# A change to a kernel

A Trainium2 kernel in Tile. Each change is traced through the code before it is run; then its result is given, and at the end why.

## The inputs

The reference program's inputs, by name, type and shape:

~~~text
x: float32 [128, 128, 256]
adj: float32 [128, 128, 128]
L0_gnn_w_se: float32 [3, 256]
L0_gnn_b_se: float32 [3]
L0_gnn_conv1_w: float32 [256, 256, 1]
L0_gnn_bn1_g: float32 [256]
L0_gnn_bn1_b: float32 [256]
L0_gnn_bn1_m: float32 [256]
L0_gnn_bn1_v: float32 [256]
L0_gnn_conv2_w: float32 [256, 256, 17]
L0_gnn_bn2_g: float32 [256]
L0_gnn_bn2_b: float32 [256]
L0_gnn_bn2_m: float32 [256]
L0_gnn_bn2_v: float32 [256]
L0_gnn_w_msg: float32 [256, 256]
L0_gnn_b_msg: float32 [256]
L0_gnn_w_ih: float32 [768, 512]
L0_gnn_b_ih: float32 [768]
L0_gnn_w_hh: float32 [768, 256]
L0_gnn_b_hh: float32 [768]
L1_gnn_W1: float32 [5, 256, 512]
L1_gnn_b1: float32 [5, 512]
L1_gnn_W2: float32 [5, 512, 256]
L1_gnn_b2: float32 [5, 256]
L1_gnn_fusion_w: float32 [5]
~~~

## The kernel

This version passes the check below.

~~~python
from contextlib import ExitStack
import concourse.bass as bass
import concourse.tile as tile
from concourse import mybir
from concourse.masks import make_identity
from concourse._compat import with_exitstack
F32 = mybir.dt.float32
AF = mybir.ActivationFunctionType
ALU = mybir.AluOpType
AX = mybir.AxisListType
P = 128
EPS = 1e-5
KW = 17
PAD = 8
BB = 4
HG = 64
OUTW = 64
LW = 80
NP_ = LW // 2
WCH = 64
NR = 2 * LW - P
PARTS = [32, 32, 32, 24, 8]
NN = 25
HID = 512
GROUPS = [
    (25, [(0, 25)]),
    (9, [(0, 9)]),
    (7, [(0, 1), (9, 6)]),
    (6, [(6, 3), (12, 3)]),
    (6, [(3, 3), (9, 3)]),
]
def _packs(size, s):
    k = -(-size * s // (P // s * s))
    b = [j * size // k for j in range(k + 1)]
    return [(b[j], b[j + 1] - b[j]) for j in range(k)]
def _chunks(size):
    out, n = [], 513
    for g, (s, _) in enumerate(GROUPS):
        for b0, nb in _packs(size, s):
            if n + nb * s > 512:
                out.append([])
                n = 0
            out[-1].append((g, b0, nb))
            n += nb * s
    return out
V_BN1, V_BN2, V_IH, V_HH, V_B1, V_B2 = 0, 8, 16, 22, 28, 48
NV = 58
STOP = object()
@with_exitstack
def gnn_kernel(ctx: ExitStack, tc: tile.TileContext, io, out: bass.AP):
    nc = tc.nc
    x, adjT = io["x"], io["adjT"]
    B, N, D = x.shape
    C = D // P
    NBLK = B // BB
    T = BB * N
    NBH = HG // BB
    NH = B // HG
    cst = ctx.enter_context(tc.tile_pool(name="cst", bufs=1))
    front = ExitStack()
    hc = front.enter_context(tc.tile_pool(name="hc", bufs=1))
    dram = ctx.enter_context(tc.tile_pool(name="dram", bufs=1, space=bass.MemoryType.DRAM))
    psum = ctx.enter_context(tc.tile_pool(name="psum", bufs=8, space=bass.MemoryType.PSUM))
    def bank():
        return psum.tile([P, 512], F32, tag="bank", name="bank")
    def row(name, n):
        return bass.AP(tensor=io[name].tensor, offset=io[name].offset, ap=[[0, P], [1, n]])
    gt = hc.tile([P, LW], F32)
    nc.sync.dma_start(gt, io["gt"])
    vec = cst.tile([P, NV], F32)
    nc.sync.dma_start(vec, io["vec"])
    fd = hc.tile([P, 2 * LW], F32)
    nc.sync.dma_start(fd, io["fd"])
    idm = cst.tile([P, N], F32)
    nc.sync.dma_start(idm, io["idm"])
    wc1 = hc.tile([P, C, D], F32)
    nc.sync.dma_start(wc1, io["wc1"].rearrange("(c p) o -> p c o", p=P))
    ident = cst.tile([P, P], F32)
    make_identity(nc, ident)
    mhalf = cst.tile([P, BB], F32)
    nc.gpsimd.memset(mhalf, -0.5)
    bn = cst.tile([P, 2, 2, C], F32)
    for j, v0 in enumerate((V_BN1, V_BN2)):
        g, b, m, v = (vec[:, v0 + 2 * q:v0 + 2 * q + 2] for q in range(4))
        sc, sh = bn[:, j, 0, :], bn[:, j, 1, :]
        ve = cst.tile([P, C], F32, name=f"bnve{j}")
        nc.vector.tensor_scalar(ve, v, EPS, None, op0=ALU.add)
        rs = cst.tile([P, C], F32, name=f"bnrs{j}")
        nc.gpsimd.tensor_tensor(rs, ve, mhalf[:, :C], op=ALU.pow)
        nc.vector.tensor_mul(sc, g, rs)
        nc.vector.tensor_mul(ve, m, sc)
        nc.vector.tensor_sub(sh, b, ve)
    sc2, sh2 = bn[:, 1, 0, :], bn[:, 1, 1, :]
    bnb = hc.tile([P, 2 * C, P], F32)
    nc.vector.tensor_copy(bnb, bn[:, 0].rearrange("p q c -> p (q c)")[:, :, None].to_broadcast([P, 2 * C, P]))
    psb = bank()
    for q in range(2 * C):
        nc.tensor.matmul(psb[:, q * P:(q + 1) * P], bnb[:, q, :], ident, start=True, stop=True)
    bnr = hc.tile([P, 2, D], F32)
    nc.scalar.copy(bnr.rearrange("p q d -> p (q d)"), psb)
    sh1 = bnr[:, 1, :]
    nc.vector.tensor_mul(wc1, wc1, bnr[:, 0:1, :].to_broadcast([P, C, D]))
    brz = cst.tile([P, 4], F32)
    nc.vector.tensor_add(brz, vec[:, V_IH:V_IH + 4], vec[:, V_HH:V_HH + 4])
    wms = cst.tile([P, C, D + 3], F32)
    bms = cst.tile([P, D + 3], F32)
    wih = cst.tile([P, 2 * C, 3 * D], F32)
    whh = cst.tile([P, C, 3 * D], F32)
    fw = cst.tile([P, 5], F32)
    def layernorm(wk, dst, src, n):
        st = wk.tile([P, BB, 6], F32, tag="st", name="st", bufs=2)
        mv = wk.tile([P, BB, 2], F32, tag="mv", name="mv", bufs=2)
        for b in range(BB):
            nc.vector.bn_stats(st[:n, b, :], src[:n, b, :])
            nc.vector.bn_aggr(mv[:n, b, :], st[:n, b, :])
        ve = wk.tile([P, BB], F32, tag="ve", name="ve", bufs=2)
        nc.vector.tensor_scalar(ve[:n], mv[:n, :, 1], EPS, None, op0=ALU.add)
        rs = wk.tile([P, BB], F32, tag="rs", name="rs", bufs=2)
        nc.gpsimd.tensor_tensor(rs[:n], ve[:n], mhalf[:n, :BB], op=ALU.pow)
        for b in range(BB):
            nc.vector.tensor_scalar(dst[:n, b, :], src[:n, b, :], mv[:n, b, 0:1], rs[:n, b:b + 1],
                                    op0=ALU.subtract, op1=ALU.mult)
    htd = [dram.tile([P, C, T], F32, tag=f"ht{i}", name=f"htd{i}") for i in range(NBLK)]
    vd = dram.tile([C, D // WCH, P, LW, WCH], F32, tag="vd", name="vd")
    yd = [dram.tile([HG, 2, LW, D], F32, tag=f"yd{h}", name=f"yd{h}") for h in range(NH)]
    def weight_spectra(pool, c, q):
        w2 = pool.tile([P, WCH // 4, P], F32, tag="w2", name="w2", bufs=2)
        nc.sync.dma_start(w2, io["w2t"][:, c, q])
        sp = pool.tile([P, LW, WCH], F32, tag="sp", name="sp", bufs=2)
        for t in range(WCH // 16):
            ps = [bank() for _ in range(4)]
            for j in range(4):
                for r in range(4):
                    nc.tensor.matmul(ps[r][:, j * LW:(j + 1) * LW], w2[32 * r:32 * r + KW, 4 * t + j, :],
                                     gt[32 * r:32 * r + KW, :], start=True, stop=True)
            for r in range(4):
                o0 = t * 16 + 4 * r
                dst, s = sp[:, :, o0:o0 + 4], ps[r][:, :4 * LW].rearrange("p (j d) -> p d j", j=4)
                if r % 2:
                    nc.vector.tensor_copy(dst, s)
                else:
                    nc.scalar.copy(dst, s)
            yield
        nc.sync.dma_start(vd[c, q], sp)
    def head(wk, X, i):
        ln = wk.tile([P, BB, D], F32, tag="ln", name="ln", bufs=3)
        nc.sync.dma_start(ln, x[i * BB:(i + 1) * BB].rearrange("b n d -> n b d"))
        layernorm(wk, ln, ln, P)
        ht = wk.tile([P, C, T], F32, tag="ht", name="ht", bufs=2)
        for c in range(C):
            ps = bank()
            for b in range(BB):
                nc.tensor.transpose(ps[:, b * N:(b + 1) * N], ln[:, b, c * P:(c + 1) * P], ident)
            nc.scalar.activation(ht[:, c, :], ps, AF.Relu)
        nc.scalar.dma_start(htd[i], ht)
        h1 = wk.tile([P, BB, D], F32, tag="h1", name="h1", bufs=2)
        for h in range(BB // 2):
            ps = bank()
            pv = ps.rearrange("p (b d) -> p b d", b=2)
            for bb in range(2):
                b = 2 * h + bb
                for c in range(C):
                    nc.tensor.matmul(pv[:, bb, :], ht[:, c, b * N:(b + 1) * N], wc1[:, c, :],
                                     start=c == 0, stop=c == C - 1)
            hv = h1[:, 2 * h:2 * h + 2, :]
            nc.vector.tensor_tensor(hv, pv, sh1[:, None, :].to_broadcast([P, 2, D]), op=ALU.add)
            nc.scalar.activation(hv, hv, AF.Relu)
        yield
        g0 = (i * BB) % HG
        for c in range(C):
            xv = X[:, c].rearrange("p a k (w g) -> p (a k) w g", w=2)
            for h in range(BB // 2):
                ps = bank()
                for bb in range(2):
                    nc.tensor.matmul(ps[:, bb * 2 * LW:(bb + 1) * 2 * LW], h1[:, 2 * h + bb, c * P:(c + 1) * P], fd,
                                     start=True, stop=True)
                s = ps[:, :4 * LW].rearrange("p (g w d) -> p d w g", g=2, w=2)
                dst = xv[:, :, :, g0 + 2 * h:g0 + 2 * h + 2]
                for w in range(2):
                    if h:
                        nc.vector.tensor_copy(dst[:, :, w], s[:, :, w])
                    else:
                        nc.scalar.copy(dst[:, :, w], s[:, :, w])
        yield
    def heads(wk, X, h, between=None):
        todo = None
        for i in range(h * NBH, (h + 1) * NBH):
            nxt = head(wk, X, i)
            next(nxt)
            if between:
                between()
            if todo:
                next(todo)
            todo = nxt
        next(todo)
    def spectral(bp, X, h):
        for p0 in range(0, NP_, 4):
            ys = bp.tile([P, 4, 2, D], F32, tag="ys", name="ys", bufs=2)
            for p in range(p0, p0 + 4):
                if p % 2 == 0:
                    v = bp.tile([P, C, D // WCH, 4, WCH], F32, tag="v", name="v", bufs=3)
                    for c in range(C):
                        nc.sync.dma_start(v[:, c], vd[c, :, :, 2 * p:2 * p + 4, :].rearrange("q i d o -> i q d o"))
                vr, vi = v[:, :, :, 2 * (p % 2), :], v[:, :, :, 2 * (p % 2) + 1, :]
                a, d = X[:, :, p, 0, :], X[:, :, p, 1, :]
                y = ys[:, p - p0]
                ps = bank()
                if p == 0:
                    for k, (u, w) in enumerate(((a, vr), (d, vi))):
                        for c in range(C):
                            nc.tensor.matmul(ps[:, k * D:(k + 1) * D], u[:, c], w[:, c], start=c == 0, stop=c == C - 1)
                    nc.scalar.copy(y.rearrange("p k o -> p (k o)"), ps)
                    continue
                s = bp.tile([P, C, P], F32, tag="s", name="s", bufs=2)
                nc.vector.scalar_tensor_tensor(s, a, -2.0, d, op0=ALU.mult, op1=ALU.subtract)
                vs = bp.tile([P, C, D // WCH, WCH], F32, tag="vs", name="vs", bufs=3)
                nc.gpsimd.tensor_tensor(vs, vr, vi, op=ALU.add)
                p1 = bank()
                for c in range(C):
                    nc.tensor.matmul(p1[:, :D], a[:, c], vs[:, c], start=c == 0, stop=c == C - 1)
                k1 = bp.tile([P, D], F32, tag="k1", name="k1", bufs=2)
                nc.scalar.copy(k1, p1[:, :D])
                for k, (u, w) in enumerate(((s, vi), (d, vr))):
                    for c in range(C):
                        nc.tensor.matmul(ps[:, k * D:(k + 1) * D], u[:, c], w[:, c], start=c == 0, stop=c == C - 1)
                nc.vector.tensor_tensor(y, ps.rearrange("p (k o) -> p k o", k=2),
                                        k1[:, None, :].to_broadcast([P, 2, D]), op=ALU.add)
            for w in range(2):
                nc.scalar.dma_start(yd[h][:, w, 2 * p0:2 * p0 + 8, :].rearrange("g d o -> g (d o)"),
                                    ys[w * HG:(w + 1) * HG].rearrange("p a k o -> p (a k o)"))
    sw = [cst.tile([P, n, 3, P], F32, name=f"sw{k}") for k, n in enumerate((3, 3, 2))]
    def gate_blocks(k):
        w, c0 = (whh, 0) if k == 2 else (wih, 2 * k)
        v = w[:, c0:c0 + 2, :].rearrange("p c (g q m) -> p c g q m", g=3, q=2)[:, :, :2 if k == 2 else 3]
        return v[:, 0, :, 0], v[:, 1, :, 0], v[:, 0, :, 1], v[:, 1, :, 1]
    def gate_weights():
        tt = nc.gpsimd.tensor_tensor
        for k in range(3):
            a11, a12, a21, a22 = gate_blocks(k)
            s2, s3, s4 = (sw[k][:, :, j] for j in range(3))
            tt(s3, a11, a21, op=ALU.subtract)
            tt(a21, a21, a22, op=ALU.add)
            tt(s2, a21, a11, op=ALU.subtract)
            tt(s4, a12, s2, op=ALU.subtract)
    with front as es:
        xp = es.enter_context(tc.tile_pool(name="xp", bufs=1))
        hk = es.enter_context(tc.tile_pool(name="hk", bufs=1))
        X = xp.tile([P, C, NP_, 2, P], F32)
        with ExitStack() as ws:
            wp = ws.enter_context(tc.tile_pool(name="wp", bufs=1))
            spectra = [weight_spectra(wp, c, q) for c in range(C) for q in range(D // WCH)]
            def some_spectra():
                for _ in range(4):
                    while spectra and next(spectra[0], STOP) is STOP:
                        spectra.pop(0)
            heads(hk, X, 0, some_spectra)
            while spectra:
                some_spectra()
        bp = es.enter_context(tc.tile_pool(name="bp", bufs=1))
        nc.sync.dma_start(wms, io["wms"].rearrange("(c p) o -> p c o", p=P))
        nc.sync.dma_start(bms, row("bms", D + 3))
        nc.sync.dma_start(fw, row("fw", 5))
        nc.sync.dma_start(wih, io["wih"].rearrange("(c p) o -> p c o", p=P))
        nc.sync.dma_start(whh, io["whh"].rearrange("(c p) o -> p c o", p=P))
        spectral(bp, X, 0)
        gate_weights()
        for h in range(1, NH):
            heads(hk, X, h)
            spectral(bp, X, h)
    wk = ctx.enter_context(tc.tile_pool(name="wk", bufs=1))
    l1 = ctx.enter_context(tc.tile_pool(name="l1", bufs=2))
    loaded, hts = {}, {}
    def load(i):
        h, g0 = divmod(i * BB, HG)
        ht = wk.tile([P, C, T], F32, tag="ht", name="ht", bufs=3)
        nc.sync.dma_start(ht, htd[i])
        at = wk.tile([P, BB, N], F32, tag="at", name="at", bufs=2)
        nc.sync.dma_start(at, adjT[i * BB:(i + 1) * BB].rearrange("b m n -> m b n"))
        y = yd[h].rearrange("g w d o -> g (w d) o")[g0:g0 + BB]
        ym = wk.tile([P, BB, D], F32, tag="ym", name="ym", bufs=2)
        nc.sync.dma_start(ym, y[:, :P, :].rearrange("g r o -> r g o"))
        yr = wk.tile([P, D], F32, tag="yr", name="yr", bufs=2)
        for b in range(BB):
            nc.sync.dma_start(yr[b * NR:(b + 1) * NR, :], y[b, P:, :])
        loaded[i] = at, ym, yr
        hts[i] = ht
    idr = wk.tile([P, T], F32)
    nc.sync.dma_start(idr, io["idr"])
    lr = wk.tile([P, 2, BB, 32], F32)
    nc.gpsimd.memset(lr, 0.0)
    nc.gpsimd.memset(lr[:, 0, :, 3:4], -1.0)
    nc.gpsimd.memset(lr[:, 1, :, 4:5], 1.0)
    fmx = cst.tile([P, 1], F32)
    nc.vector.reduce_max(fmx, fw, axis=AX.X)
    fsb = cst.tile([P, 5], F32)
    nc.vector.tensor_scalar(fsb, fw, fmx, None, op0=ALU.subtract)
    fex = cst.tile([P, 5], F32)
    nc.scalar.activation(fex, fsb, AF.Exp)
    fsm = cst.tile([P, 1], F32)
    nc.vector.reduce_sum(fsm, fex, axis=AX.X)
    frc = cst.tile([P, 1], F32)
    nc.vector.reciprocal(frc, fsm)
    nw = cst.tile([P, 5], F32)
    nc.vector.tensor_scalar(nw, fex, frc, None, op0=ALU.mult)
    nb2 = cst.tile([P, 5, C], F32)
    nc.vector.tensor_mul(nb2, vec[:, V_B2:V_B2 + 5 * C].rearrange("p (g c) -> p g c", c=C),
                         nw[:, :, None].to_broadcast([P, 5, C]))
    bmask = {}
    for s in [s for s, _ in GROUPS] + [32]:
        if s in bmask:
            continue
        nb = P // s
        bm = cst.tile([P, nb], F32, name=f"bm{s}")
        nc.gpsimd.memset(bm, 1.0)
        nc.gpsimd.affine_select(out=bm, in_=bm, compare_op=ALU.is_ge, fill=0.0, base=0,
                                pattern=[[-s, nb]], channel_multiplier=1)
        nc.gpsimd.affine_select(out=bm, in_=bm, compare_op=ALU.is_ge, fill=0.0, base=s - 1,
                                pattern=[[s, nb]], channel_multiplier=-1)
        bmask[s] = bm
    A_s, xcs, xns, ts, msgs, outs, lrs, xts = ({} for _ in range(8))
    def conv_out(i):
        ht = hts[i]
        _, ym, yr = loaded[i]
        xc = wk.tile([P, C, T], F32, tag="xc", name="xc", bufs=2)
        for o in range(C):
            ps = bank()
            nc.tensor.matmul(ps, yr[:, o * P:(o + 1) * P], idr, start=True, stop=False)
            for b in range(BB):
                nc.tensor.matmul(ps[:, b * N:(b + 1) * N], ym[:, b, o * P:(o + 1) * P], idm,
                                 start=False, stop=b == BB - 1)
            u = wk.tile([P, T], F32, tag="el", name="u", bufs=2)
            nc.vector.scalar_tensor_tensor(u, ps, sc2[:, o:o + 1], ht[:, o, :], op0=ALU.mult, op1=ALU.add)
            nc.scalar.activation(xc[:, o, :], u, AF.Relu, bias=sh2[:, o:o + 1])
            yield
        xcs[i] = xc
    def messages(i):
        ht = hts[i]
        msg = wk.tile([P, BB, D], F32, tag="msg", name="msg", bufs=1)
        for b in range(BB):
            ps = bank()
            for c in range(C):
                nc.tensor.matmul(ps[:, :D + 3], ht[:, c, b * N:(b + 1) * N], wms[:, c, :], start=c == 0, stop=c == C - 1)
            nc.vector.tensor_tensor(msg[:, b, :], ps[:, :D], bms[:, :D], op=ALU.add)
            nc.vector.tensor_tensor(lr[:, 1, b, 0:3], ps[:, D:D + 3], bms[:, D:], op=ALU.add)
            if b % 2:
                nc.scalar.activation(msg[:, b - 1:b + 1, :], msg[:, b - 1:b + 1, :], AF.Relu)
                if b == 1:
                    yield
        msgs[i] = msg
        sv = lr[:, 1, :, 0:3]
        nc.vector.tensor_scalar(lr[:, 0, :, 0:3], sv, 2.0, None, op0=ALU.mult)
        s2 = wk.tile([P, BB, 3], F32, tag="sse", name="sse", bufs=2)
        nc.vector.tensor_mul(s2, sv, sv)
        nc.vector.reduce_sum(lr[:, 1, :, 3:4], s2, axis=AX.X)
        nc.vector.tensor_scalar(lr[:, 0, :, 4:5], lr[:, 1, :, 3:4], -1.0, None, op0=ALU.mult)
        yield
    def edge_terms(i):
        ps = bank()
        for k in range(2):
            nc.tensor.transpose(ps[:, k * P:(k + 1) * P], lr[:, k].rearrange("p b r -> p (b r)"), ident)
        lt = wk.tile([P, P], F32, tag="lt", name="lt", bufs=2)
        nc.scalar.copy(lt, ps[:, :P])
        rt = wk.tile([P, BB, N], F32, tag="rt", name="rt", bufs=1)
        nc.vector.tensor_tensor(rt, ps[:, None, P:2 * P].to_broadcast([P, BB, N]),
                                bmask[32][:, :, None].to_broadcast([P, BB, N]), op=ALU.mult)
        lrs[i] = lt, rt
    def edges(i):
        at, _, _ = loaded.pop(i)
        lt, rt = lrs.pop(i)
        pd = bank()
        nc.tensor.matmul(pd, lt, rt.rearrange("p b n -> p (b n)"), start=True, stop=True)
        e = wk.tile([P, BB, N], F32, tag="e", name="e", bufs=1)
        nc.scalar.activation(e.rearrange("p b n -> p (b n)"), pd, AF.Exp)
        nc.vector.tensor_mul(e, e, at)
        A_s[i] = e
    def x_nmp(i):
        e, msg = A_s.pop(i), msgs.pop(i)
        xn = wk.tile([P, C, T], F32, tag="xn", name="xn", bufs=2)
        for c in range(C):
            ps = bank()
            for b in range(BB):
                nc.tensor.matmul(ps[:, b * N:(b + 1) * N], msg[:, b, c * P:(c + 1) * P], e[:, b, :],
                                 start=True, stop=True)
            if c:
                nc.vector.tensor_copy(xn[:, c, :], ps)
            else:
                nc.scalar.copy(xn[:, c, :], ps)
            yield
        xns[i] = xn
    H = T // 2
    def quarters(d):
        return d[:, 0, :H], d[:, 0, H:], d[:, 1, :H], d[:, 1, H:]
    def gate_inputs(i):
        tt = []
        for k, (d, eng) in enumerate(((xcs[i], nc.gpsimd), (xns[i], nc.vector), (hts[i], nc.gpsimd))):
            t = wk.tile([P, 4, H], F32, tag=f"t{k}", name=f"t{k}")
            b11, b12, b21, b22 = quarters(d)
            eng.tensor_tensor(t[:, 0], b12, b11, op=ALU.subtract)
            eng.tensor_tensor(t[:, 1], b22, t[:, 0], op=ALU.subtract)
            eng.tensor_tensor(t[:, 2], b22, b12, op=ALU.subtract)
            eng.tensor_tensor(t[:, 3], t[:, 1], b21, op=ALU.subtract)
            tt.append(t)
        ts[i] = tt
    def gates(i, between, nxt):
        ht, ins, tt = hts.pop(i), (xcs.pop(i), xns.pop(i)), ts.pop(i)
        ins = ins + (ht,)
        def small(name):
            return wk.tile([P, H], F32, tag=name, name=name, bufs=2)
        def unit(g, pairs, dst, order, hook=None):
            got = {}
            for j in order:
                ps = bank()[:, :H]
                for n, k in enumerate(pairs):
                    a11, a12, s1, a22 = (v[:, g] for v in gate_blocks(k))
                    s2, s3, s4 = (sw[k][:, g, m] for m in range(3))
                    b11, b12, b21, b22 = quarters(ins[k])
                    t1, t2, t3, t4 = (tt[k][:, m] for m in range(4))
                    w, d = ((a11, b11), (a12, b21), (s4, b22), (a22, t4), (s1, t1), (s2, t2), (s3, t3))[j - 1]
                    nc.tensor.matmul(ps, w, d, start=n == 0, stop=n == len(pairs) - 1)
                if j == 1:
                    got["m1"] = small("m1")
                    nc.scalar.copy(got["m1"], ps)
                elif j == 2:
                    nc.vector.tensor_tensor(dst[:, 0, :H], ps, got["m1"], op=ALU.add)
                elif j == 6:
                    got["u2"] = small("u2")
                    nc.vector.tensor_tensor(got["u2"], ps, got["m1"], op=ALU.add)
                elif j == 5:
                    got["m5"] = small("m5")
                    nc.scalar.copy(got["m5"], ps)
                    got["u4"] = small("u4")
                    nc.gpsimd.tensor_tensor(got["u4"], got["u2"], got["m5"], op=ALU.add)
                elif j == 3:
                    nc.vector.tensor_tensor(dst[:, 0, H:], ps, got["u4"], op=ALU.add)
                elif j == 7:
                    got["u3"] = small("u3")
                    nc.vector.tensor_tensor(got["u3"], ps, got["u2"], op=ALU.add)
                    nc.gpsimd.tensor_tensor(dst[:, 1, H:], got["u3"], got["m5"], op=ALU.add)
                else:
                    nc.vector.tensor_tensor(dst[:, 1, :H], got["u3"], ps, op=ALU.subtract)
                    if hook:
                        hook()
                count[0] += 1
                if count[0] % 2 == 0:
                    between()
        count = [0]
        o = wk.tile([P, C, T], F32, tag="o", name="o", bufs=2)
        r = o
        unit(0, (2, 0, 1), r, (1, 2, 6, 5, 3, 7, 4))
        for q in range(C):
            nc.scalar.activation(r[:, q, :], r[:, q, :], AF.Sigmoid, bias=brz[:, q:q + 1])
        phs = []
        for q in range(C):
            ps = bank()
            for c in range(C):
                col = 2 * D + q * P
                nc.tensor.matmul(ps, whh[:, c, col:col + P], ht[:, c, :], start=c == 0, stop=c == C - 1)
            phs.append(ps)
        between()
        for q in range(C):
            nc.vector.scalar_tensor_tensor(r[:, q, :], phs[q], vec[:, V_HH + 4 + q:V_HH + 5 + q], r[:, q, :],
                                           op0=ALU.add, op1=ALU.mult)
        nn = wk.tile([P, C, T], F32, tag="nn", name="nn", bufs=1)
        unit(2, (0, 1), nn, (1, 2, 6, 5, 3, 7, 4))
        for q in range(C):
            nc.vector.tensor_add(nn[:, q, :], nn[:, q, :], r[:, q, :])
            nc.scalar.activation(nn[:, q, :], nn[:, q, :], AF.Tanh, bias=vec[:, V_IH + 4 + q:V_IH + 5 + q])
        z = wk.tile([P, C, T], F32, tag="z", name="z", bufs=1)
        unit(1, (2, 0, 1), z, (1, 6, 5, 7, 4, 2, 3), nxt)
        for q in range(C):
            nc.vector.tensor_sub(o[:, q, :], ht[:, q, :], nn[:, q, :])
        for q in range(C):
            nc.scalar.activation(z[:, q, :], z[:, q, :], AF.Sigmoid, bias=brz[:, 2 + q:3 + q])
            nc.vector.tensor_mul(o[:, q, :], o[:, q, :], z[:, q, :])
            nc.vector.tensor_add(o[:, q, :], o[:, q, :], nn[:, q, :])
        outs[i] = o
    def back(i):
        xt, o = xts.pop(i), outs.pop(i)
        for h in range(BB // 2):
            ps = bank()
            pv = ps.rearrange("p (b d) -> p b d", b=2)
            for bb in range(2):
                b = 2 * h + bb
                for c in range(C):
                    nc.tensor.transpose(pv[:, bb, c * P:(c + 1) * P], o[:, c, b * N:(b + 1) * N], ident)
            nc.vector.tensor_add(xt[:, 2 * h:2 * h + 2, :], pv, xt[:, 2 * h:2 * h + 2, :])
        k, b0 = where[i]
        for g, (s, runs) in enumerate(GROUPS):
            at = 0
            dst = xg[k][g][b0 * s:(b0 + BB) * s, :].rearrange("(b m) d -> m b d", b=BB)
            for r0, rn in runs:
                nc.sync.dma_start(dst[at:at + rn], xt[r0:r0 + rn])
                at += rn
        nc.sync.dma_start(out[i * BB:(i + 1) * BB, NN:, :].rearrange("b n d -> n b d"), xt[NN:, :, :])
    xg = [[dram.tile([size * s, D], F32, tag=f"xg{k}_{g}", name=f"xg{k}_{g}") for g, (s, _) in enumerate(GROUPS)]
          for k, size in enumerate(PARTS)]
    first_of = [sum(PARTS[:k]) for k in range(len(PARTS) + 1)]
    where = [next((k, i * BB - first_of[k]) for k in range(len(PARTS)) if i * BB < first_of[k + 1])
             for i in range(NBLK)]
    def pack_load(k, g, b0, nb):
        s = GROUPS[g][0]
        n = nb * s
        adj = l1.tile([P, NN], F32, tag="adj", name="adj", bufs=6)
        r0 = (first_of[k] + b0) * s
        nc.sync.dma_start(adj[:n, :s], io[f"adj{g}"][r0:r0 + n, :])
        hg = l1.tile([P, D], F32, tag="hg", name="hg", bufs=6)
        nc.sync.dma_start(hg[:n], xg[k][g][b0 * s:b0 * s + n, :])
        return adj, hg
    def pack_rows(g, nb, adj, hg):
        s = GROUPS[g][0]
        n = nb * s
        deg = l1.tile([P, 5], F32, tag="deg", name="deg", bufs=4)
        st = l1.tile([P, 6], F32, tag="st", name="st", bufs=4)
        pw = l1.tile([P, 4], F32, tag="pw", name="pw", bufs=4)
        nc.vector.reduce_sum(deg[:n, 0:1], adj[:n, :s], axis=AX.X)
        nc.vector.tensor_scalar(deg[:n, 0:1], deg[:n, 0:1], 1.0, None, op0=ALU.add)
        nc.vector.tensor_scalar(deg[:n, 1:2], deg[:n, 0:1], 0.0, None, op0=ALU.is_equal)
        nc.vector.tensor_add(pw[:n, 0:1], deg[:n, 0:1], deg[:n, 1:2])
        nc.vector.bn_stats(st[:n], hg[:n])
        nc.vector.bn_aggr(deg[:n, 2:4], st[:n])
        nc.vector.tensor_scalar(pw[:n, 1:2], deg[:n, 3:4], EPS, None, op0=ALU.add)
        nc.gpsimd.tensor_tensor(pw[:n, 2:4], pw[:n, 0:2], mhalf[:n, 0:2], op=ALU.pow)
        dinv = deg[:n, 4:5]
        nc.vector.tensor_sub(dinv, pw[:n, 2:3], deg[:n, 1:2])
        nc.vector.tensor_scalar(hg[:n], hg[:n], deg[:n, 2:3], pw[:n, 3:4], op0=ALU.subtract, op1=ALU.mult)
        nc.scalar.activation(hg[:n], hg[:n], AF.Relu)
        bd = l1.tile([P, P], F32, tag="bd", name="bd", bufs=3)
        nc.vector.scalar_tensor_tensor(
            bd[:n, :n].rearrange("p (b m) -> p b m", b=nb), adj[:n, None, :s].to_broadcast([n, nb, s]), dinv,
            bmask[s][:n, :nb, None].to_broadcast([n, nb, s]), op0=ALU.mult, op1=ALU.mult)
        nc.vector.scalar_tensor_tensor(bd[:n, :n], ident[:n, :n], dinv, bd[:n, :n], op0=ALU.mult, op1=ALU.add)
        return hg, bd, dinv
    def pack_adj(n, hg, bd, dinv):
        pt = bank()
        nc.tensor.transpose(pt[:n, :n], bd[:n, :n], ident[:n, :n])
        nt = l1.tile([P, P], F32, tag="nt", name="nt", bufs=9)
        nc.vector.tensor_scalar(nt[:n, :n], pt[:n, :n], dinv, None, op0=ALU.mult)
        return hg, nt
    def layer1(k):
        size = PARTS[k]
        tag = "f" if size > 8 else f"f{size}"
        f = l1.tile([P, C, size if size <= 8 else max(PARTS), NN], F32, tag=tag, name=tag, bufs=1 if size > 8 else 2)
        chunks = _chunks(size)
        packs = [p for c in chunks for p in c]
        loads, rows, ready, late = {}, {}, {}, []
        w1s, w2s = {}, {}
        def weights(ws, name, key, bufs, shape, ahead):
            while len(ws) < min(len(GROUPS), ahead):
                g = len(ws)
                ws[g] = l1.tile(shape, F32, tag=name, name=name, bufs=bufs)
                nc.sync.dma_start(ws[g], io[key][g].rearrange("(c p) o -> p c o", p=P))
        def weights1(ahead):
            weights(w1s, "w1", "w1", 2, [P, C, HID], ahead)
        def weights2(ahead):
            weights(w2s, "w2", "w2", 3, [P, HID // P, D], ahead)
        def prepare(j):
            if 0 <= j + 5 < len(packs):
                loads[j + 5] = pack_load(k, *packs[j + 5])
            if 0 <= j + 3 < len(packs):
                g, _, nb = packs[j + 3]
                rows[j + 3] = pack_rows(g, nb, *loads.pop(j + 3))
            if 0 <= j + 1 < len(packs):
                g, _, nb = packs[j + 1]
                ready[j + 1] = pack_adj(nb * GROUPS[g][0], *rows.pop(j + 1))
        def last(g, b0, nb, s2, nt):
            s, runs = GROUPS[g]
            n = nb * s
            po = bank()
            for c in range(C):
                nc.tensor.matmul(po[:, c * P:c * P + n], s2[:n, c * P:(c + 1) * P], nt[:n, :n], start=True, stop=True)
            og = None if g == 0 else l1.tile([P, C, P], F32, tag="og", name="og", bufs=2)
            for c in range(C):
                dst = og[:, c, :n] if g else f[:, c, b0:b0 + nb, :].rearrange("p b m -> p (b m)")
                nc.scalar.activation(dst, po[:, c * P:c * P + n], AF.Relu, bias=nb2[:, g, c:c + 1], scale=nw[:, g:g + 1])
            if g:
                at = 0
                ov = og[:, :, :n].rearrange("p c (b m) -> p c b m", b=nb)
                for r0, rn in runs:
                    for c in range(C):
                        fv = f[:, c, b0:b0 + nb, r0:r0 + rn]
                        nc.vector.tensor_add(fv, fv, ov[:, c, :, at:at + rn])
                    at += rn
        for j in (-5, -4):
            prepare(j)
        weights1(1)
        weights2(1)
        for _ in range(8):
            yield
        for j in (-3, -2, -1):
            prepare(j)
            yield
        j = 0
        for chunk in chunks:
            ax = l1.tile([P, C, 512], F32, tag="ax", name="ax", bufs=2)
            work, segs, at = [], {}, 0
            for g, b0, nb in chunk:
                n = nb * GROUPS[g][0]
                prepare(j)
                hg, nt = ready.pop(j)
                j += 1
                ps = bank()
                for c in range(C):
                    nc.tensor.matmul(ps[:, c * P:c * P + n], hg[:n, c * P:(c + 1) * P], nt[:n, :n], start=True, stop=True)
                nc.vector.tensor_copy(ax[:, :, at:at + n], ps[:, :C * P].rearrange("p (c m) -> p c m", c=C)[:, :, :n])
                work.append((g, b0, nb, nt, at))
                segs[g] = (segs[g][0] if g in segs else at, at + n)
                at += n
                if late:
                    last(*late.pop(0))
                yield
            hh = l1.tile([P, HID // P, 512], F32, tag="hh", name="hh", bufs=1)
            for g, (m0, m1) in segs.items():
                weights1(g + 2)
                weights2(g + 2)
                m = m1 - m0
                per = 2 if m <= 256 else 1
                for q0 in range(0, HID // P, per):
                    ps = bank()
                    pv = ps.rearrange("p (q m) -> p q m", q=per)[:, :, :m]
                    for q in range(q0, q0 + per):
                        for c in range(C):
                            nc.tensor.matmul(pv[:, q - q0, :], w1s[g][:, c, q * P:(q + 1) * P], ax[:, c, m0:m1],
                                             start=c == 0, stop=c == C - 1)
                    for q in range(q0, q0 + per):
                        b1 = vec[:, V_B1 + 4 * g + q:V_B1 + 4 * g + q + 1]
                        if q % 2:
                            nc.vector.tensor_scalar(hh[:, q, m0:m1], pv[:, q - q0, :], b1, 0.0, op0=ALU.add, op1=ALU.max)
                        else:
                            nc.scalar.activation(hh[:, q, m0:m1], pv[:, q - q0, :], AF.Relu, bias=b1)
                    if late:
                        last(*late.pop(0))
                    yield
            for g, b0, nb, nt, at in work:
                n = nb * GROUPS[g][0]
                ps = bank()
                for q in range(HID // P):
                    nc.tensor.matmul(ps[:n, :D], hh[:, q, at:at + n], w2s[g][:, q, :], start=q == 0, stop=q == HID // P - 1)
                s2 = l1.tile([P, D], F32, tag="s2", name="s2", bufs=3)
                nc.scalar.copy(s2[:n, :], ps[:n, :D])
                if late:
                    last(*late.pop(0))
                late.append((g, b0, nb, s2, nt))
                yield
        while late:
            last(*late.pop(0))
            yield
        n = BB * NN
        for b0 in range(0, size, BB):
            x1 = l1.tile([P, D], F32, tag="x1", name="x1", bufs=3)
            nc.sync.dma_start(x1[:n], xg[k][0][b0 * NN:b0 * NN + n, :])
            ps = bank()
            for c in range(C):
                nc.tensor.transpose(ps[:n, c * P:(c + 1) * P], f[:, c, b0:b0 + BB, :].rearrange("p b m -> p (b m)"), ident)
            nc.vector.tensor_add(x1[:n], x1[:n], ps[:n, :D])
            for b in range(BB):
                nc.sync.dma_start(out[first_of[k] + b0 + b, :NN, :], x1[b * NN:(b + 1) * NN, :])
            yield
    def before_gates(i):
        yield from messages(i)
        inverse = conv_out(i)
        next(inverse)
        yield
        edge_terms(i)
        for _ in inverse:
            yield
        edges(i)
        yield
        yield from x_nmp(i)
    def after_gates(i):
        back(i)
        yield
    load(0)
    load(1)
    for _ in before_gates(0):
        pass
    gate_inputs(0)
    layer1s = []
    for i in range(NBLK):
        first = []
        if i + 1 < NBLK:
            first.append(before_gates(i + 1))
        if i:
            first.append(after_gates(i - 1))
        def step():
            for q, k in ((first, 1), (layer1s, 2 if i * BB > first_of[-3] else 1)):
                for _ in range(k):
                    while q and next(q[0], STOP) is STOP:
                        q.pop(0)
        if i + 2 < NBLK:
            load(i + 2)
        xts[i] = wk.tile([P, BB, D], F32, tag="xt", name="xt", bufs=2)
        nc.sync.dma_start(xts[i], x[i * BB:(i + 1) * BB].rearrange("b n d -> n b d"))
        def nxt():
            while first:
                step()
            if i + 1 < NBLK:
                gate_inputs(i + 1)
        gates(i, step, nxt)
        for k in range(len(PARTS)):
            if i * BB == first_of[k + 1]:
                layer1s.append(layer1(k))
    for _ in after_gates(NBLK - 1):
        pass
    layer1s.append(layer1(len(PARTS) - 1))
    next(layer1s[-1])
    while layer1s:
        step()
def _spectral_constants():
    import numpy as np
    f = np.arange(1, NP_)
    def rows(t):
        t = np.asarray(t)
        c = np.cos(2 * np.pi * np.outer(np.arange(NP_ + 1), t) / LW)
        s = np.sin(2 * np.pi * np.outer(np.arange(NP_ + 1), t) / LW)
        return c, s
    gt = np.zeros((P, NP_, 2))
    fd = np.zeros((P, 2, NP_, 2))
    inv = np.zeros((2, NP_, 2, P))
    c, s = rows(np.arange(KW))
    for r in range(4):
        k = slice(32 * r, 32 * r + KW)
        gt[k, 0, 0], gt[k, 0, 1] = c[0], c[NP_]
        gt[k, 1:, 0], gt[k, 1:, 1] = c[f].T, s[f].T
    for w in range(2):
        n0, n1 = max(0, w * OUTW - PAD), min(P, w * OUTW + OUTW + PAD)
        c, s = rows(np.arange(n0, n1) - (w * OUTW - PAD))
        fd[n0:n1, w, 0, 0], fd[n0:n1, w, 0, 1] = c[0], c[NP_]
        fd[n0:n1, w, 1:, 0], fd[n0:n1, w, 1:, 1] = c[f].T, (-s[f] - c[f]).T
        c, s = rows(np.arange(OUTW))
        n = slice(w * OUTW, (w + 1) * OUTW)
        inv[w, 0, 0, n], inv[w, 0, 1, n] = c[0] / LW, c[NP_] / LW
        inv[w, 1:, 0, n], inv[w, 1:, 1, n] = 2 * c[f] / LW, -2 * s[f] / LW
    inv = inv.reshape(2 * LW, P)
    idr = np.zeros((BB, NR, BB, P))
    for b in range(BB):
        idr[b, :, b] = inv[P:]
    d = {"gt": gt.reshape(P, LW), "fd": fd.reshape(P, 2 * LW), "idm": inv[:P], "idr": idr.reshape(P, BB * P)}
    return {k: np.ascontiguousarray(v, dtype=np.float32) for k, v in d.items()}
def _lay_out(a):
    import numpy as np
    cc = np.ascontiguousarray
    def cols(v):
        return v.reshape(-1, P).T
    w = {k[7:]: v for k, v in a.items() if k.startswith("L0_gnn_")}
    l = {k[7:]: v for k, v in a.items() if k.startswith("L1_gnn_")}
    d = {"x": cc(a["x"]), "adjT": cc(a["adj"].transpose(0, 2, 1))}
    d["vec"] = cc(np.concatenate(
        [cols(w[f"bn{j}_{q}"]) for j in (1, 2) for q in "gbmv"]
        + [cols(w["b_ih"]), cols(w["b_hh"]), cols(l["b1"]), cols(l["b2"])], axis=1))
    d["wc1"] = cc(w["conv1_w"][:, :, 0].T)
    w2 = w["conv2_w"].reshape(-1, WCH // 16, 4, 4, 2, P, KW).transpose(2, 6, 4, 0, 1, 3, 5)
    d["w2t"] = np.zeros((4, 32) + w2.shape[2:], np.float32)
    d["w2t"][:, :KW] = w2
    d["w2t"] = d["w2t"].reshape(P, 2, -1, WCH // 4, P)
    d.update(_spectral_constants())
    d["wms"] = cc(np.concatenate([w["w_msg"], w["w_se"]]).T)
    d["bms"] = cc(np.concatenate([w["b_msg"], w["b_se"]]))
    d["wih"] = cc(w["w_ih"].T)
    d["whh"] = cc(w["w_hh"].T)
    d["w1"] = cc(l["W1"])
    d["w2"] = cc(l["W2"])
    d["fw"] = cc(l["fusion_w"])
    for g, (s, runs) in enumerate(GROUPS):
        idx = [r0 + j for r0, rn in runs for j in range(rn)]
        d[f"adj{g}"] = cc(a["adj"][:, idx][:, :, idx].reshape(-1, s))
    return d
def kernel(**inputs):
    import numpy as np
    import concourse.bacc as bacc
    from concourse.bass_utils import run_bass_kernel_spmd
    data = _lay_out({k: np.asarray(v) for k, v in inputs.items()})
    nc = bacc.Bacc("TRN2", target_bir_lowering=False, num_devices=1)
    arrays, io = {}, {}
    for name, a in data.items():
        arrays[f"in_{name}_dram"] = a
        io[name] = nc.dram_tensor(f"in_{name}_dram", a.shape, mybir.dt.from_np(a.dtype), kind="ExternalInput").ap()
    out = nc.dram_tensor("out_0_dram", data["x"].shape, F32, kind="ExternalOutput").ap()
    with tile.TileContext(nc) as tc:
        gnn_kernel(tc, io, out)
    r = run_bass_kernel_spmd(nc, [arrays], core_ids=[0])
    return r.results[0]["out_0_dram"]
~~~

## The check

Each version is built for the chip and then run in the instruction-level simulator with its race detector on. The run must end, and the outputs must be finite and agree with the reference within bounds. A version can fail by a data race, a semaphore race, a deadlock, NaN or inf, wrong values, a read of memory that it has not written, or a refusal by the build. The simulator fills memory that was never written with NaN and refuses most reads of bytes that still belong to an earlier tile. Tile gives a tile its slot at its first write; tiles of one tag take their slots in the order in which the code first writes them, while other ready work may be reordered; a deadlock over slots is found when the kernel is built.

## Change 1, to the kernel above

~~~diff
--- before.py
+++ after.py
@@ -19,7 +19,7 @@
 NP_ = LW // 2
 WCH = 64
 NR = 2 * LW - P
-PARTS = [32, 32, 32, 24, 8]
+PARTS = [32, 32, 32, 16, 8, 8]
 NN = 25
 HID = 512
 GROUPS = [
@@ -440,10 +440,7 @@
                     nc.vector.tensor_tensor(dst[:, 1, :H], got["u3"], ps, op=ALU.subtract)
                     if hook:
                         hook()
-                count[0] += 1
-                if count[0] % 2 == 0:
-                    between()
-        count = [0]
+                between()
         o = wk.tile([P, C, T], F32, tag="o", name="o", bufs=2)
         r = o
         unit(0, (2, 0, 1), r, (1, 2, 6, 5, 3, 7, 4))
@@ -582,15 +579,17 @@
                     at += rn
         for j in (-5, -4):
             prepare(j)
-        weights1(1)
-        weights2(1)
+        weights1(2)
+        weights2(3)
         for _ in range(8):
             yield
         for j in (-3, -2, -1):
             prepare(j)
             yield
+        ends = {g: n + 1 for n, (g, _, _) in enumerate(packs)}
         j = 0
         for chunk in chunks:
+            j0 = j
             ax = l1.tile([P, C, 512], F32, tag="ax", name="ax", bufs=2)
             work, segs, at = [], {}, 0
             for g, b0, nb in chunk:
@@ -607,11 +606,9 @@
                 at += n
                 if late:
                     last(*late.pop(0))
-                yield
+                yield j + 5 >= len(packs)
             hh = l1.tile([P, HID // P, 512], F32, tag="hh", name="hh", bufs=1)
             for g, (m0, m1) in segs.items():
-                weights1(g + 2)
-                weights2(g + 2)
                 m = m1 - m0
                 per = 2 if m <= 256 else 1
                 for q0 in range(0, HID // P, per):
@@ -629,8 +626,10 @@
                             nc.scalar.activation(hh[:, q, m0:m1], pv[:, q - q0, :], AF.Relu, bias=b1)
                     if late:
                         last(*late.pop(0))
+                    if q0 + per == HID // P and j >= ends[g]:
+                        weights1(g + 3)
                     yield
-            for g, b0, nb, nt, at in work:
+            for m, (g, b0, nb, nt, at) in enumerate(work):
                 n = nb * GROUPS[g][0]
                 ps = bank()
                 for q in range(HID // P):
@@ -640,6 +639,8 @@
                 if late:
                     last(*late.pop(0))
                 late.append((g, b0, nb, s2, nt))
+                if j0 + m + 1 == ends[g]:
+                    weights2(g + 4)
                 yield
         while late:
             last(*late.pop(0))
@@ -655,52 +656,57 @@
             for b in range(BB):
                 nc.sync.dma_start(out[first_of[k] + b0 + b, :NN, :], x1[b * NN:(b + 1) * NN, :])
             yield
-    def before_gates(i):
-        yield from messages(i)
-        inverse = conv_out(i)
-        next(inverse)
-        yield
-        edge_terms(i)
-        for _ in inverse:
-            yield
-        edges(i)
-        yield
-        yield from x_nmp(i)
-    def after_gates(i):
-        back(i)
-        yield
+    def beside_gates(i):
+        if i < NBLK:
+            yield from messages(i)
+            inverse = conv_out(i)
+            next(inverse)
+            yield
+            edge_terms(i)
+            yield
+            for _ in inverse:
+                yield
+            edges(i)
+            yield
+        if i > 1:
+            back(i - 2)
+            yield
+        if i < NBLK:
+            yield from x_nmp(i)
     load(0)
     load(1)
-    for _ in before_gates(0):
+    for _ in beside_gates(0):
         pass
     gate_inputs(0)
     layer1s = []
     for i in range(NBLK):
-        first = []
-        if i + 1 < NBLK:
-            first.append(before_gates(i + 1))
-        if i:
-            first.append(after_gates(i - 1))
+        first = beside_gates(i + 1)
+        turn = [0]
         def step():
-            for q, k in ((first, 1), (layer1s, 2 if i * BB > first_of[-3] else 1)):
-                for _ in range(k):
-                    while q and next(q[0], STOP) is STOP:
-                        q.pop(0)
+            turn[0] += 1
+            if turn[0] % 2 and next(first, STOP) is not STOP:
+                return
+            while layer1s and next(layer1s[0], STOP) is STOP:
+                layer1s.pop(0)
         if i + 2 < NBLK:
             load(i + 2)
         xts[i] = wk.tile([P, BB, D], F32, tag="xt", name="xt", bufs=2)
         nc.sync.dma_start(xts[i], x[i * BB:(i + 1) * BB].rearrange("b n d -> n b d"))
         def nxt():
-            while first:
-                step()
+            for _ in first:
+                pass
             if i + 1 < NBLK:
                 gate_inputs(i + 1)
         gates(i, step, nxt)
         for k in range(len(PARTS)):
             if i * BB == first_of[k + 1]:
                 layer1s.append(layer1(k))
-    for _ in after_gates(NBLK - 1):
-        pass
+    back(NBLK - 1)
+    while len(layer1s) > 1:
+        step()
+    for loaded_all in layer1s[0]:
+        if loaded_all:
+            break
     layer1s.append(layer1(len(PARTS) - 1))
     next(layer1s[-1])
     while layer1s:
~~~

### Trace

1. The diff, in order.
- `PARTS = [32, 32, 32, 16, 8, 8]`: part boundaries, `xg` DRAM tiles, tags `f` and `f8`.
- `between()` after every product in `unit`: more steps per `gates` call, and tag `bank` traffic.
- `weights1(2)`, `weights2(3)` at the head of `layer1`: tags `w1` (bufs 2) and `w2` (bufs 3).
- `ends`, `j0`, and `yield j + 5 >= len(packs)`: a yielded value.
- The loads `weights1(g + 2)`/`weights2(g + 2)` become `weights1(g + 3)` after a group's last hidden product and `weights2(g + 4)` after its last output product.
- `beside_gates` replaces two generators, and `back` moves into it: tags `o`, `xt`, `msg`, `xn`.
- `step` alternates between `first` and `layer1s`.
- The tail: drain to one generator, advance it to a true value, then start the last part.

2. Parts. `first_of` = 0, 32, 64, 96, 112, 120, 128, so NBLK = 32. `layer1(k)` joins after `gates(i)` when `i*4 == first_of[k+1]`: i = 8, 16, 24, 28, 30 for k = 0 to 4. Are the rows in DRAM by then? `gates(i)` drains `beside_gates(i + 1)` in `nxt`, and that holds `back(i - 1)`. At i = 30 blocks 0 to 29 are emitted, which is 120 batches. Part 5 starts after `back(NBLK - 1)`. Every `xg` row is written in code before its load.

3. `f` tiles. Size 16 takes tag `f` with the shape of `max(PARTS)` = 32, bufs 1. Both size-8 parts take `f8`, bufs 2. No shape grows.

4. Tags `o` and `xt`, bufs 2. Does `o(i)` find a slot? It follows `o(i-2)`, last read in `back(i - 2)`, which `gates(i-1)` emitted through `beside_gates(i)`. `xt(i)` is written at the start of iteration i and likewise needs `back(i - 2)`. First trips: `beside_gates(0)` and `(1)` skip `back` by `if i > 1`; `beside_gates(2)` calls `back(0)`, with `outs[0]` set. Last trip: `beside_gates(32)` does only `back(30)`. These close.

5. `msg` has bufs 1. `messages(i+1)` writes it after `x_nmp(i)` was drained in the previous iteration's `nxt`. `gate_inputs(i + 1)` follows the drain, so `xns[i+1]` exists. After the hook, unit 1 still runs j = 2 and 3, whose operands are `b21` and `b22`, not `tt`. The t tiles with bufs 1 can therefore be released. Closed.

6. PSUM. `phs` holds two of eight banks across one `between()`. A step's generator takes one bank at a time there, or two in turn, and evicts each by lines already emitted. No cycle arises.

7. Weights inside one `layer1`. Is `w1[2]` in place for group 2, and does it wait only on finished readers? `w1[g+2]` is written after the last matmul of group g, since `j >= ends[g]` means that every pack of g is already in this or an earlier chunk. It takes the slot of `w1[g]`. `w2[g+3]` is written when `j0 + m + 1 == ends[g]`, after the last reader of `w2[g]`. The caps 2 and 3 match the bufs, so one part on its own is sound. It holds both `w1` slots from its first advance, and requests `w1[2]`, `w1[3]`, `w1[4]` only in its hidden phase.

8. That makes overlapping parts delicate: where does part 4 stand when part 5 is started? Steps per `gates`: 7 + 1 + 7 + 7 = 22. `beside_gates` has 9 yields in a middle trip (messages 2, inverse 2, edge terms 1, edges 1, back 1, `x_nmp` 2). Odd turns 1 to 17 serve it, so turns 19 and 21 fall through, and `layer1s` gets 11 + 2 = 13 advances.

9. Part 2 (size 32) has 16 packs in four chunks of four packs. Its yields are 8 + 3 + 16 + 18 + 16 + 1 + 8 = 70. From i = 25 through 30 there are 6 × 13 = 78 advances, and the 71st ends it and enters part 3. Part 3 has then made 8 yields. In `gates(31)` `first` yields once, leaving 21 advances, so part 3 stands at 29.

10. Part 3 (size 16): 9 packs, two chunks, yields 8 + 3 + 9 + 14 + 9 + 1 + 4 = 48. So two generators remain after the loop, and `while len(layer1s) > 1: step()` finishes part 3. The same call pops it and goes on to `next(layer1s[0])`, so part 4 makes exactly its first yield: packs 0 and 1 loaded, `w1[0..1]` and `w2[0..2]` written.

11. Part 4 (size 8): rows 100, 100, 72, 56, 48, 48 sum to 424, one chunk, `len(packs)` = 6. The `for loaded_all` loop passes 7 more bare yields and 3 from the prepare loop (all None). Then comes the first pack: `prepare(0)` loads pack 5, j becomes 1, and `1 + 5 >= 6` is True. The loop breaks there. The list still refers to the generator, so it stays alive.

12. What does that True cover? Only the `adj` and `hg` loads. At the break no hidden product of part 4 has been emitted, and `w1s` holds groups 0 and 1 only. Groups 2, 3, 4 of `w1` and 3, 4 of `w2` are still to be written.

13. Next, `next(layer1s[-1])` runs part 5 up to its first yield: two pack loads (bufs 6, six plus two in turn, whose release needs only part 4's early packs), then `weights1(2)` and `weights2(3)`. In code order the `w1` writes are now: part 4 g0, g1; part 5 g0, g1; part 4 g2, g3, g4. A tag's tiles are first written in that order with two slots. Part 5 g0 and g1 therefore take the slots that part 4 g0 and g1 free, and part 4 g2 needs the release of part 5 g0.

14. Can part 5 g0 be released early? Its readers are part 5's hidden matmuls into `bank()` tiles. Those come after part 4's group 2 `bank()` tiles in the same tag, and eight slots cannot be passed out of order: part 4's group 2 bank is first written by a matmul that reads `w1[2]`. Part 5's `ax` matmuls and its `hh` (bufs 1) also stand behind part 4's. So part 4 `w1[2]` waits on part 5's matmuls, and those wait on part 4's group 2 matmul. The cycle is closed on every schedule. `w2` has the same shape: part 5's three writes stand before part 4's `w2[3]`.

15. Remaining places: `ends` is defined before its use, `m` in `enumerate` does not clash after the segment loop, and operands and engines are unchanged. No race or stale read stands out, and the slots are ordered by Tile.

16. Weighing: the single fault is the slot cycle over `w1` (and `w2`) at the tail, independent of timing. The forecast is a deadlock, found when the kernel is built.

Verdict before the run: it deadlocks (chance of passing: 4 in 100).

### Result

The version deadlocked.

~~~text
DeadlockException: Deadlock detected!
Tile w2_16502 (needed by I-16503, InstDMACopy from kernel.py::548) is waiting for a slot of tag 'w2' (without tag= or offset=, a tile's tag is its name) of pool 'l1' (bufs=3); all of that tag's slots are held by w2_16386, w2_16388, w2_16390.
Tile w1_16593 (needed by I-16594, InstDMACopy from kernel.py::548) is waiting for a slot of tag 'w1' (without tag= or offset=, a tile's tag is its name) of pool 'l1' (bufs=2); all of that tag's slots are held by w1_16498, w1_16500.
Tile deg_16866 (needed by I-16869, InstTensorReduce from kernel.py::512) is waiting for a slot of tag 'deg' (without tag= or offset=, a tile's tag is its name) of pool 'l1' (bufs=4); all of that tag's slots are held by deg_16773, deg_16794, deg_16815, deg_16841.
Tile x1_17117 (needed by I-17118, InstDMACopy from kernel.py::651) is waiting for a slot of tag 'x1' (without tag= or offset=, a tile's tag is its name) of pool 'l1' (bufs=3); all of that tag's slots are held by x1_16749, x1_16759, x1_17107.
Tile bd_16855 (needed by I-16856, InstTensorScalarPtr from kernel.py::525) is waiting for a slot of tag 'bd' (without tag= or offset=, a tile's tag is its name) of pool 'l1' (bufs=3); all of that tag's slots are held by bd_16787, bd_16808, bd_16829.
If the tiles on a line above must be live at the same time, raise bufs= for their tag or give some of them another tag.
  line 784, in kernel: with tile.TileContext(nc) as tc:
~~~

## Trying a fix

Step 13 already found this fault. By creation order, `w1_16498` and `w1_16500` are part 5's first two `w1` tiles, `w1_16593` is part 4's `w1[2]` behind them, and `w2_16502` is part 5's first `w2`, behind part 4's `w2_16386`, `w2_16388` and `w2_16390`.

~~~diff
--- before.py
+++ after.py
@@ -607,5 +607,5 @@
                 if late:
                     last(*late.pop(0))
-                yield j + 5 >= len(packs)
+                yield
             hh = l1.tile([P, HID // P, 512], F32, tag="hh", name="hh", bufs=1)
             for g, (m0, m1) in segs.items():
@@ -642,5 +642,5 @@
                 if j0 + m + 1 == ends[g]:
                     weights2(g + 4)
-                yield
+                yield len(w2s) == len(GROUPS)
         while late:
             last(*late.pop(0))
~~~

Part 4 now yields true after its third output product, where `weights2(5)` has been reached; all five `w1` tiles were written in its hidden phase. Part 5's two `w1` and three `w2` tiles then wait only for part 4 readers that need no later weight tile. `adj` and `hg` keep six slots, whose part 4 readers are already emitted. Buffer sizes are unchanged. A second fault hidden by the deadlock is the remaining risk, and it weighs little. Chance of passing: 92 in 100.

The patched version passed the check.

The pass confirms that part 5's head may run once part 4 has asked for all its weights; the patched version was not run on a chip. The patch cures the fault. It gives up overlap: part 5's pack loads, which need no such wait, also move 18 yields later. The forecast's "all five `w1` tiles were written in its hidden phase" is false: groups 0 and 1 come from `weights1(2)` at the head.

## Why change 1 failed

The rule comes from the check's text: tiles of one tag are first written in code order, so an unfinished part's later weights queue behind a started part's. In the passing kernel the head took one slot of each tag, by `weights1(1)` and `weights2(1)`, which left one `w1` and two `w2` slots for the unfinished part to rotate through.

On a chip. The build stops while the instructions are being ordered, so no program exists and nothing reaches a chip.

The trace in hindsight. The forecast of a deadlock was right. Steps 12 to 14 decided it: at the break only groups 0 and 1 of `w1` exist, and part 5's two writes come before part 4's `w1[2]`.

Recounted, these hold: 22 steps, 9 yields, 13 advances, 70 and 48 yields, position 29, six packs, 424 rows.

Step 14's argument from the order of the `bank()` tiles is not shown by the message, which lists no bank wait; it rests on the check's rule of first writes in code order. `hh` with bufs=1 would not do in its place: it holds back the copies out of the banks, not the matmuls that read `w1`.

The `w2` cycle named in steps 14 and 16 is also gone from the patched version, since its true value comes only after `weights2(g + 4)` has reached the fifth group. The pass settles the doubts of steps 4 to 6 for the check.

To carry over. When a generator that prefetches into a shared tag is started before another has finished, list that tag's first writes across both in code order, and check that the unfinished one's later tiles do not queue behind the new one's full set of slots.
